# A change to a kernel

A Trainium2 kernel in Tile for eight cores. Each change is traced through the code before it is run; then its result is given, and at the end why.

## The reference

~~~python
import numpy as np
import jax
import jax.numpy as jnp
def _softmax(x, axis=-1):
    return jax.nn.softmax(x, axis=axis)
def _gelu(x):
    return jax.nn.gelu(x, approximate=True)
def _silu(x):
    return jax.nn.silu(x)
def _sigmoid(x):
    return jax.nn.sigmoid(x)
def _layernorm(x, axis=-1, eps=1e-05):
    m = jnp.mean(x, axis=axis, keepdims=True)
    v = jnp.var(x, axis=axis, keepdims=True)
    return (x - m) / jnp.sqrt(v + eps)
def _scatter_add(tgt, idx, src, axis=0):
    return tgt.at[idx].add(src)
def _segment_sum(src, seg, n):
    return jax.ops.segment_sum(src, seg, n)
kernel_name = 'mk_seq_preln_d1_jaxref_r8_f909ba'
def setup_float32(seed: int=0):
    np.random.seed(seed)
    _w = jnp.asarray
    def _L0_attn_setup():
        import jax, jax.numpy as jnp
        import numpy as np
        D_MODEL = 128
        N_HEADS = 16
        D_K = D_MODEL // N_HEADS
        B, S = (4, 256)
        key = jax.random.key(0)
        ks = jax.random.split(key, 9)
        sc = 1.0 / np.sqrt(D_MODEL)
        return {'x': jax.random.normal(ks[0], (B, S, D_MODEL), dtype=jnp.float32), 'Wq': jax.random.normal(ks[1], (D_MODEL, D_MODEL), dtype=jnp.float32) * sc, 'bq': jax.random.normal(ks[2], (D_MODEL,), dtype=jnp.float32) * 0.02, 'Wk': jax.random.normal(ks[3], (D_MODEL, D_MODEL), dtype=jnp.float32) * sc, 'bk': jax.random.normal(ks[4], (D_MODEL,), dtype=jnp.float32) * 0.02, 'Wv': jax.random.normal(ks[5], (D_MODEL, D_MODEL), dtype=jnp.float32) * sc, 'bv': jax.random.normal(ks[6], (D_MODEL,), dtype=jnp.float32) * 0.02, 'Wo': jax.random.normal(ks[7], (D_MODEL, D_MODEL), dtype=jnp.float32) * sc, 'bo': jax.random.normal(ks[8], (D_MODEL,), dtype=jnp.float32) * 0.02}
    _L0_attn_in = _L0_attn_setup()
    def _L0_ffn_setup():
        import jax, jax.numpy as jnp
        import numpy as np
        B, S, D, F, E = (8, 128, 128, 512, 8)
        EPS = 1e-05
        key = jax.random.key(0)
        ks = jax.random.split(key, 4)
        s = 0.02
        return {'input_features': jax.random.normal(ks[0], (B, S, D), jnp.float32), 'centroids': jax.random.normal(ks[1], (E, D), jnp.float32) * 0.1, 'ln_g': jnp.ones((E, D), jnp.float32), 'ln_b': jnp.zeros((E, D), jnp.float32), 'w1': jax.random.normal(ks[2], (E, D, F), jnp.float32) * s, 'b1': jnp.zeros((E, F), jnp.float32), 'w2': jax.random.normal(ks[3], (E, F, D), jnp.float32) * s, 'b2': jnp.zeros((E, D), jnp.float32)}
    _L0_ffn_in = _L0_ffn_setup()
    _d = {'L0_attn_x': _L0_attn_in['x'], 'L0_attn_Wq': _L0_attn_in['Wq'], 'L0_attn_bq': _L0_attn_in['bq'], 'L0_attn_Wk': _L0_attn_in['Wk'], 'L0_attn_bk': _L0_attn_in['bk'], 'L0_attn_Wv': _L0_attn_in['Wv'], 'L0_attn_bv': _L0_attn_in['bv'], 'L0_attn_Wo': _L0_attn_in['Wo'], 'L0_attn_bo': _L0_attn_in['bo'], 'L0_ffn_centroids': _L0_ffn_in['centroids'], 'L0_ffn_ln_g': _L0_ffn_in['ln_g'], 'L0_ffn_ln_b': _L0_ffn_in['ln_b'], 'L0_ffn_w1': _L0_ffn_in['w1'], 'L0_ffn_b1': _L0_ffn_in['b1'], 'L0_ffn_w2': _L0_ffn_in['w2'], 'L0_ffn_b2': _L0_ffn_in['b2']}
    _x0 = _d['L0_attn_x']
    _d['L0_attn_x'] = jax.random.normal(jax.random.fold_in(jax.random.key(0), 1), (4, 1024, 128), dtype=_x0.dtype)
    del _x0
    return _d
def reference_float32(L0_attn_x, L0_attn_Wq, L0_attn_bq, L0_attn_Wk, L0_attn_bk, L0_attn_Wv, L0_attn_bv, L0_attn_Wo, L0_attn_bo, L0_ffn_centroids, L0_ffn_ln_g, L0_ffn_ln_b, L0_ffn_w1, L0_ffn_b1, L0_ffn_w2, L0_ffn_b2):
    def _L0_attn_ref(x, Wq, bq, Wk, bk, Wv, bv, Wo, bo):
        import jax, jax.numpy as jnp
        import numpy as np
        D_MODEL = 128
        N_HEADS = 16
        D_K = D_MODEL // N_HEADS
        B, S = (4, 256)
        b, s, _ = x.shape
        q = (x @ Wq + bq).reshape(b, s, N_HEADS, D_K).transpose(0, 2, 1, 3)
        k = (x @ Wk + bk).reshape(b, s, N_HEADS, D_K).transpose(0, 2, 1, 3)
        v = (x @ Wv + bv).reshape(b, s, N_HEADS, D_K).transpose(0, 2, 1, 3)
        scores = jnp.einsum('bhqd,bhkd->bhqk', q, k) / jnp.sqrt(jnp.float32(D_K))
        attn = jax.nn.softmax(scores, axis=-1)
        out = jnp.einsum('bhqk,bhkd->bhqd', attn, v)
        out = out.transpose(0, 2, 1, 3).reshape(b, s, D_MODEL)
        return out @ Wo + bo
    def _L0_ffn_ref(input_features, centroids, ln_g, ln_b, w1, b1, w2, b2):
        import jax, jax.numpy as jnp
        import numpy as np
        B, S, D, F, E = (8, 128, 128, 512, 8)
        EPS = 1e-05
        x = input_features.reshape(-1, D)
        aff = jax.lax.stop_gradient(x @ centroids.T)
        eid = jnp.argmax(aff, axis=-1)
        alpha = jax.nn.sigmoid(jnp.sum(x * centroids[eid], axis=-1, keepdims=True))
        mu = jnp.mean(x, axis=-1, keepdims=True)
        var = jnp.mean((x - mu) ** 2, axis=-1, keepdims=True)
        xn = (x - mu) * jax.lax.rsqrt(var + EPS)
        xln = xn * ln_g[eid] + ln_b[eid]
        onehot = jax.nn.one_hot(eid, E, dtype=x.dtype)
        ffn = jnp.zeros_like(x)
        for e in range(E):
            h = jax.nn.relu(xln @ w1[e] + b1[e])
            ffn = ffn + onehot[:, e:e + 1] * (h @ w2[e] + b2[e])
        out = x + alpha * ffn
        return out.reshape(input_features.shape)
    x = L0_attn_x
    x = x + _L0_attn_ref(_layernorm(x, axis=-1), L0_attn_Wq, L0_attn_bq, L0_attn_Wk, L0_attn_bk, L0_attn_Wv, L0_attn_bv, L0_attn_Wo, L0_attn_bo)
    x = x + _L0_ffn_ref(_layernorm(x, axis=-1), L0_ffn_centroids, L0_ffn_ln_g, L0_ffn_ln_b, L0_ffn_w1, L0_ffn_b1, L0_ffn_w2, L0_ffn_b2)
    return x
_drawn_inputs = setup_float32
def setup_float32(seed=0):
    import zlib
    import numpy as np
    out = dict(_drawn_inputs(seed))
    spreads = {'L0_ffn_ln_g': (1.0, 0.6),
     'L0_ffn_ln_b': (0.0, 2.0),
     'L0_ffn_b1': (0.0, 0.638),
     'L0_ffn_b2': (0.0, 0.1)}
    factors = {'L0_attn_bq': 21.886, 'L0_attn_bk': 64.0}
    for name, (base, spread) in spreads.items():
        noise = np.random.default_rng([zlib.crc32(name.encode()), seed]).standard_normal(out[name].shape)
        drawn = base * np.exp(spread * noise) if base else spread * noise
        out[name] = jnp.asarray(drawn.astype(out[name].dtype))
    for name, factor in factors.items():
        out[name] = (out[name] * factor).astype(out[name].dtype)
    return out
def setup_inputs():
    return {k: jnp.asarray(v).astype(jnp.bfloat16) for k, v in setup_float32(0).items()}
def reference(**inputs):
    out = reference_float32(**{k: v.astype(jnp.float32) for k, v in inputs.items()})
    return jax.tree.map(lambda v: v.astype(jnp.bfloat16), out)
~~~

## The kernel

This version passes the check below. Lines that stand in the diff are not repeated here, as marked.

~~~python
import math
from concourse import mybir
import concourse.bass as bass
from concourse.masks import make_identity
F32 = mybir.dt.float32
BF = mybir.dt.bfloat16
AF = mybir.ActivationFunctionType
OP = mybir.AluOpType
# ... lines 9 to 14 stand in the diff
    nc = tc.nc
    out = outs[0]
# ... lines 17 to 159 stand in the diff
                        QT[32 * j:32 * j + 32, g, t * 128:(t + 1) * 128],
                        start=True, stop=True,
                    )
            ps = []
            for s in ss:
# ... lines 165 to 202 stand in the diff
                def s_w(e=e):
                    ps = msp.tile([128, 512], F32, tag="m", name="w1ps")
                    nc.tensor.matmul(ps[:], mln[:, e, :], w1[:, e, :], start=True, stop=False)
                    nc.tensor.matmul(ps[:], selc[:, e, :], b1r[:], start=False, stop=True)
                    nc.vector.tensor_copy(w1p[:, e, :], ps[:])
                yield s_w
        every = [cst.tile([128, 8, 128], BF, name=f"every{t}") for t in range(4)]
        mine = [cst.tile([128, 128], BF, name=f"mine{t}") for t in range(4)]
        class Post:
            def __init__(self, t, cc, tail=False):
                self.t, self.cc, self.tail = t, cc, tail
            def ps(self, shape, dt, name):
                if self.tail:
                    return scp.tile(shape, dt, tag="s", name=name)
                return msp.tile(shape, dt, tag="m", name=name)
            def outp(self):
                t = self.t
                ps = self.ps([128, 128], F32, "ops")
# ... lines 221 to 227 stand in the diff
                nc.vector.bn_aggr(m2[:], s6[:])
                ve = wk.tile([128, 2], F32, tag="ve", name="ve")
                nc.vector.tensor_scalar(ve[:, 0:1], m2[:, 1:2], EPS, None, op0=OP.add)
                nc.vector.tensor_scalar(ve[:, 1:2], m2[:, 1:2], 1.0 + EPS, EPS * EPS, op0=OP.mult, op1=OP.add)
                r2 = wk.tile([128, 2], F32, tag="r2", name="r2")
                if self.tail:
                    lv = wk.tile([128, 2], F32, tag="lv", name="lv")
                    nc.scalar.activation(lv[:], ve[:], AF.Ln)
                    nc.scalar.activation(r2[:], lv[:], AF.Exp, scale=-0.5)
                else:
                    nc.gpsimd.tensor_tensor(r2[:], ve[:], mhalf[:, 0:2], op=OP.pow)
# ... lines 239 to 245 stand in the diff
                nc.gpsimd.tensor_scalar(xs[:], x1[:], m2[:, 0:1], r2[:, 0:1], op0=OP.subtract, op1=OP.mult)
                nc.gpsimd.tensor_add(xs[:], xs[:], x1[:])
                self.xn, self.xs, self.rho, self.xb = xn, xs, rho, xb
            def tr(self):
                ps = self.ps([128, 128], F32, "xnps")
                nc.tensor.transpose(ps[:], self.xn[:], identf[:])
# ... lines 252 to 257 stand in the diff
                nc.tensor.matmul(ps[:], self.xnf[:], gT[:, 64:72], start=True, stop=True)
                af = wk.tile([128, 8], F32, tag="af", name="af")
                nc.vector.tensor_copy(af[:], ps[:])
                m8 = wk.tile([128, 8], F32, tag="m8", name="m8")
                i8 = wk.tile([128, 8], mybir.dt.uint32, tag="i8", name="i8")
                nc.vector.max_with_indices(out_max=m8[:], out_indices=i8[:], in_=af[:])
                i0 = wk.tile([128, 1], F32, tag="i0", name="i0")
                nc.vector.tensor_copy(i0[:], i8[:, 0:1])
# ... lines 266 to 274 stand in the diff
                ez = wk.tile([128, 1], F32, tag="ez", name="ez")
                nc.scalar.activation(ez[:], z[:], AF.Exp, scale=-1.0)
                nc.vector.tensor_scalar(ez[:], ez[:], 1.0, None, op0=OP.add)
                nc.vector.reciprocal(ez[:], ez[:])
# ... lines 279 to 284 stand in the diff
                nc.gpsimd.tensor_add(bt[:, 0:2, :], bt[:, 0:2, :], bt[:, 2:4, :])
                nc.gpsimd.tensor_add(bt[:, 0, :], bt[:, 0, :], bt[:, 1, :])
                nc.gpsimd.tensor_add(self.xs[:], self.xs[:], bt[:, 0, :])
            def xm(self, q):
                if q == 0:
                    self.xmt = wk.tile([128, NE, 128], BF, tag="xm", name="xm")
                    self.ht = wk.tile([128, 4, 128], BF, tag="ht", name="ht")
                ps = self.ps([128, 4, 128], F32, "xmps")
                nc.tensor.matmul(ps[:], self.xb[:], self.dm[:, 4 * q:4 * q + 4, :], start=True, stop=True)
                nc.vector.tensor_copy(self.xmt[:, 4 * q:4 * q + 4, :], ps[:])
            def h(self, f):
                ps = self.ps([128, 128], F32, "hps")
                for e in range(NE):
                    nc.tensor.matmul(ps[:], w1p[:, e, f * 128:(f + 1) * 128], self.xmt[:, e, :], start=(e == 0), stop=(e == NE - 1))
                nc.vector.tensor_scalar(self.ht[:, f, :], ps[:], 0.0, None, op0=OP.max)
            def y(self, q):
                ps = self.ps([128, 2, 128], F32, "yps")
                for f in range(4):
                    nc.tensor.matmul(ps[:], self.ht[:, f, :], w2[:, f, 2 * q:2 * q + 2, :], start=(f == 0), stop=(f == 3))
                self.comb(ps, 2 * q)
            def comb(self, ps, e0):
                for i in range(2):
                    e = e0 + i
# ... lines 308 to 319 stand in the diff
                    for f in range(4):
                        nc.tensor.matmul(ps[:, f, :], w1p[:, e, f * 128:(f + 1) * 128], xbt[:], start=True, stop=True)
                    ht = wk.tile([128, 4, 128], BF, tag=f"hd{e}", name="hd")
                    if e % 2 == 0:
                        nc.scalar.activation(ht[:], ps[:], AF.Relu)
                    else:
                        nc.vector.tensor_scalar(ht[:], ps[:], 0.0, None, op0=OP.max)
# ... lines 327 to 392 stand in the diff
~~~

## The check

Each version is built for the chip and then run in the instruction-level simulator with its race detector on. The run must end, and the outputs must be finite and agree with the reference within bounds. A version can fail by a data race, a semaphore race, a deadlock, NaN or inf, wrong values, a read of memory that it has not written, or a refusal by the build. The simulator fills memory that was never written with NaN and refuses most reads of bytes that still belong to an earlier tile. Tile gives a tile its slot at its first write; tiles of one tag take their slots in the order in which the code first writes them, while other ready work may be reordered; a deadlock over slots is found when the kernel is built.

## Change 1, to the kernel above

~~~diff
--- before.py
+++ after.py
@@ -9,6 +9,7 @@
 ET = mybir.EngineType
 EPS = 1e-5
 NE = 8
+ONES2 = 1.0019378662109375
 def input_shard_spec():
     return {"L0_attn_x": (("core_a", "core_b"), None, None)}
 def kernel(tc, ins, outs):
@@ -17,143 +18,184 @@
     x_in = ins["L0_attn_x"]
     with (
         tc.sbuf_pool(name="cst", bufs=1) as cst,
-        tc.sbuf_pool(name="pp", bufs=8) as pp,
+        tc.sbuf_pool(name="pp", bufs=14) as pp,
         tc.sbuf_pool(name="wk", bufs=2) as wk,
         tc.psum_pool(name="sc", bufs=3) as scp,
-        tc.psum_pool(name="pv", bufs=1) as pvp,
-        tc.psum_pool(name="ms", bufs=1) as msp,
+        tc.psum_pool(name="ms", bufs=2) as msp,
     ):
-        pid = nc.sync.partition_id()
-        half = pid % 2
-        xt = cst.tile([128, 8, 128], BF, name="xt")
-        wraw = {n: cst.tile([128, 128], BF, name="raw" + n) for n in ("Wq", "Wk", "Wv")}
-        brow = cst.tile([1, 2, 16, 32], BF, name="brow")
-        nc.vector.memset(brow[:], 0.0)
-        nc.vector.memset(brow[:, 1, :, 8:9], 1.0)
-        for n in ("Wk", "Wq"):
-            nc.scalar.dma_start(out=wraw[n][:], in_=ins["L0_attn_" + n][:, :])
-        nc.scalar.dma_start(out=brow[:, 1, :, 0:8], in_=ins["L0_attn_bk"][:].rearrange("(o h d) -> o h d", o=1, d=8))
-        nc.scalar.dma_start(out=brow[:, 0, :, 0:8], in_=ins["L0_attn_bq"][:].rearrange("(o h d) -> o h d", o=1, d=8))
-        nc.scalar.dma_start(out=wraw["Wv"][:], in_=ins["L0_attn_Wv"][:, :])
-        bvb = cst.tile([128, 16, 8], BF, name="bvb")
-        nc.scalar.dma_start(out=bvb[:].rearrange("p h d -> p (h d)"), in_=ins["L0_attn_bv"][:].partition_broadcast(128))
-        nc.sync.dma_start(out=xt[:, 0:4, :], in_=x_in[0, bass.ds(half * 512, 512), :].rearrange("(p t) d -> p t d", t=4))
-        nc.sync.dma_start(out=xt[:, 4:8, :], in_=x_in[0, bass.ds(512 - half * 512, 512), :].rearrange("(p t) d -> p t d", t=4))
-        nc.scalar.preload_act_table_set("natural_log_exp_and_others")
-        wqp = cst.tile([128, 16, 32], BF, name="wqp")
-        wkp = cst.tile([128, 16, 32], BF, name="wkp")
-        nc.vector.memset(wkp[:].bitcast(F32), 0.0)
-        nc.vector.memset(wqp[:].bitcast(F32), 0.0)
-        epst = cst.tile([128, 1], F32, name="epst")
-        nc.vector.memset(epst[:], EPS)
-        mhalf = cst.tile([128, 4], F32, name="mhalf")
-        nc.gpsimd.memset(mhalf[:], -0.5)
-        one1 = cst.tile([1, 1], BF, name="one1")
-        nc.vector.memset(one1[:], 1.0)
-        ident = cst.tile([128, 128], BF, name="ident")
-        make_identity(nc, ident[:])
-        vaug = cst.tile([128, 8, 16, 32], BF, name="vaug")
-        nc.gpsimd.memset(vaug[:], 1.0)
-        wop = cst.tile([128, 4, 128], BF, name="wop")
-        nc.gpsimd.memset(wop[:], 0.0)
-        gbc = cst.tile([128, 128], BF, name="gbc")
-        nc.gpsimd.memset(gbc[:], 0.0)
-        nc.sync.dma_start(out=gbc[0:8, :], in_=ins["L0_ffn_ln_g"][:, :])
-        nc.sync.dma_start(out=gbc[32:40, :], in_=ins["L0_ffn_ln_b"][:, :])
-        nc.sync.dma_start(out=gbc[64:72, :], in_=ins["L0_ffn_centroids"][:, :])
-        b1r = cst.tile([8, 512], BF, name="b1r")
-        nc.sync.dma_start(out=b1r[:], in_=ins["L0_ffn_b1"][:, :])
-        w1 = cst.tile([128, NE, 512], BF, name="w1")
-        w2 = cst.tile([128, 4, NE, 128], BF, name="w2")
-        for e in range(0, NE, 2):
-            nc.sync.dma_start(out=w1[:, e:e + 2, :], in_=ins["L0_ffn_w1"][e:e + 2, :, :].rearrange("e d f -> d e f"))
-        for j in range(4):
-            nc.sync.dma_start(
-                out=wop[32 * j:32 * j + 8, :, :],
-                in_=ins["L0_attn_Wo"][:, :].rearrange("(g j d) m -> j d g m", g=4, j=4)[j],
-            )
-        nc.sync.dma_start(out=wop[8:9, 0, :], in_=ins["L0_attn_bo"][:].rearrange("(o m) -> o m", o=1))
-        b2bc = cst.tile([128, NE, 128], BF, name="b2bc")
-        nc.sync.dma_start(out=b2bc[:].rearrange("p e m -> p (e m)"), in_=ins["L0_ffn_b2"][:, :].rearrange("e m -> (e m)").partition_broadcast(128))
-        for f in range(4):
-            nc.sync.dma_start(out=w2[:, f], in_=ins["L0_ffn_w2"][:, f * 128:(f + 1) * 128, :].rearrange("e f m -> f e m"))
-        iota8 = cst.tile([128, 8], F32, name="iota8")
-        nc.gpsimd.iota(iota8[:], pattern=[[1, 8]], base=0, channel_multiplier=0, allow_small_or_imprecise_dtypes=True)
-        identf = cst.tile([128, 128], F32, name="identf")
-        nc.gpsimd.tensor_copy(identf[:], ident[:])
-        ident3 = cst.tile([128, 128], BF, name="ident3")
-        lastr = cst.tile([128, 1], F32, name="lastr")
-        nc.gpsimd.tensor_copy(lastr[:], ident[:, 127:128])
-        nc.gpsimd.tensor_scalar(ident3[:], ident[:], lastr[:], None, op0=OP.subtract)
-        nc.gpsimd.memset(ident3[:, 127:128], 0.0)
-        selc = cst.tile([8, 8, 128], BF, name="selc")
-        nc.gpsimd.memset(selc[:], 0.0)
-        nc.gpsimd.tensor_copy(selc[:, :, 127:128].rearrange("k e o -> k (e o)"), ident[0:8, 0:8])
-        mln = cst.tile([128, NE, 128], BF, name="mln")
-        w1p = cst.tile([128, NE, 512], BF, name="w1p")
-        gT = cst.tile([128, 72], F32, name="gT")
-        xT = cst.tile([128, 1024], BF, name="xT")
-        QT = cst.tile([128, 4, 512], BF, name="QT")
-        KT = cst.tile([128, 4, 1024], BF, name="KT")
-        bcol = cst.tile([128, 8], F32, name="bcol")
-        xnb = [cst.tile([128, 128], BF, name=f"xnb{i}") for i in range(2)]
-        for i in range(2):
-            nc.gpsimd.memset(xnb[i][:, 127:128], 1.0)
-        st = cst.tile([128, 8, 6], F32, name="st")
-        mv = cst.tile([128, 8, 2], F32, name="mv")
-        rstd = cst.tile([128, 8], F32, name="rstd")
-        xh = cst.tile([128, 8, 128], BF, name="xh")
-        def prep_w(dst, n):
-            nc.vector.tensor_copy(dst[:, :, 0:8], wraw[n][:].rearrange("p (h d) -> p h d", d=8))
-        def ln_half(hf):
-            sl = slice(hf * 4, hf * 4 + 4)
-            for t in range(hf * 4, hf * 4 + 4):
-                nc.vector.bn_stats(st[:, t, :], xt[:, t, :])
-                nc.vector.bn_aggr(mv[:, t, :], st[:, t, :])
-            if hf == 0:
-                nc.scalar.activation(rstd[:, sl], mv[:, sl, 1], AF.Ln, bias=epst[:])
-                nc.scalar.activation(rstd[:, sl], rstd[:, sl], AF.Exp, scale=-0.5)
-            else:
-                nc.gpsimd.tensor_scalar(rstd[:, sl], mv[:, sl, 1], EPS, None, op0=OP.add)
-                nc.gpsimd.tensor_tensor(rstd[:, sl], rstd[:, sl], mhalf[:], op=OP.pow)
-            for t in range(hf * 4, hf * 4 + 4):
-                nc.vector.tensor_scalar(xh[:, t, :], xt[:, t, :], mv[:, t, 0:1], rstd[:, t:t + 1], op0=OP.subtract, op1=OP.mult)
-            if hf == 0:
-                tp = scp.tile([128, 512], BF, tag="s", name="tp")
-            else:
-                tp = msp.tile([128, 512], BF, tag="m", name="tp")
+        C = lambda shape, dt, name: cst.tile(shape, dt, name=name)
+        xt = C([128, 2, 2, 2, 128], BF, "xt")
+        xtf = xt[:].rearrange("p a h i d -> p (a h i) d")
+        xq = C([128, 2, 2, 128], BF, "xq")
+        wraw = {n: C([128, 128], BF, "raw" + n) for n in ("Wq", "Wk", "Wv")}
+        brow = C([1, 2, 16, 32], BF, "brow")
+        bvb = C([128, 16, 8], BF, "bvb")
+        wqp = C([128, 16, 32], BF, "wqp")
+        wkp = C([128, 16, 32], BF, "wkp")
+        epst = C([128, 1], F32, "epst")
+        mhalf = C([128, 4], F32, "mhalf")
+        one1 = C([1, 128], BF, "one1")
+        ident = C([128, 128], BF, "ident")
+        vaug = C([128, 8, 16, 32], BF, "vaug")
+        wop = C([128, 4, 128], BF, "wop")
+        gbc = C([128, 128], BF, "gbc")
+        b1r = C([8, 512], BF, "b1r")
+        w1 = C([128, NE, 512], BF, "w1")
+        w2 = C([128, 4, NE, 128], BF, "w2")
+        b2bc = C([128, NE, 128], BF, "b2bc")
+        iota8 = C([128, 8], F32, "iota8")
+        identf = C([128, 128], F32, "identf")
+        ident3 = C([128, 128], BF, "ident3")
+        lastr = C([128, 1], F32, "lastr")
+        selc = C([8, 8, 128], BF, "selc")
+        mln = C([128, NE, 128], BF, "mln")
+        w1p = C([128, NE, 512], BF, "w1p")
+        gT = C([128, 72], F32, "gT")
+        gTb = C([128, 8], BF, "gTb")
+        xT = C([128, 1024], BF, "xT")
+        QT = C([128, 4, 512], BF, "QT")
+        KT = C([128, 4, 1024], BF, "KT")
+        bcol = C([128, 8], F32, "bcol")
+        xnb = [C([128, 128], BF, f"xnb{i}") for i in range(2)]
+        xbt = C([128, 128], BF, "xbt")
+        st = C([128, 8, 6], F32, "st")
+        mv = C([128, 8, 2], F32, "mv")
+        rstd = C([128, 8], F32, "rstd")
+        nmr = C([128, 8], F32, "nmr")
+        xh = C([128, 8, 128], BF, "xh")
+        with tc.manual_schedule():
+            half_pe = nc.tensor.partition_id() % 2
+            half_pool = nc.gpsimd.partition_id() % 2
+            xv = x_in[0].rearrange("(h p a i) d -> a p h (i d)", h=2, a=2, i=2)
+            for a in range(2):
+                nc.sync.dma_start(out=xt[:, a].rearrange("p h i d -> p h (i d)"), in_=xv[a])
+            for n in ("Wk", "Wq"):
+                nc.scalar.dma_start(out=wraw[n][:], in_=ins["L0_attn_" + n][:, :])
+            nc.scalar.preload_act_table_set("natural_log_exp_and_others")
+            nc.gpsimd.memset(brow[:], 0.0)
+            nc.gpsimd.memset(brow[:, 1, :, 8:9], 1.0)
+            nc.sync.dma_start(out=brow[:, 1, :, 0:8], in_=ins["L0_attn_bk"][:].rearrange("(o h d) -> o h d", o=1, d=8))
+            nc.sync.dma_start(out=brow[:, 0, :, 0:8], in_=ins["L0_attn_bq"][:].rearrange("(o h d) -> o h d", o=1, d=8))
+            nc.sync.dma_start(out=wraw["Wv"][:], in_=ins["L0_attn_Wv"][:, :])
+            nc.sync.dma_start(out=bvb[:].rearrange("p h d -> p (h d)"), in_=ins["L0_attn_bv"][:].partition_broadcast(128))
+            make_identity(nc, ident[:])
+            nc.gpsimd.memset(one1[:], 1.0)
+            nc.gpsimd.memset(gbc[:], 0.0)
+            nc.sync.dma_start(out=gbc[0:8, :], in_=ins["L0_ffn_ln_g"][:, :])
+            nc.sync.dma_start(out=gbc[32:40, :], in_=ins["L0_ffn_ln_b"][:, :])
+            nc.sync.dma_start(out=gbc[64:72, :], in_=ins["L0_ffn_centroids"][:, :])
+            nc.sync.dma_start(out=b1r[:], in_=ins["L0_ffn_b1"][:, :])
+            for e in range(0, NE, 2):
+                nc.sync.dma_start(out=w1[:, e:e + 2, :], in_=ins["L0_ffn_w1"][e:e + 2, :, :].rearrange("e d f -> d e f"))
+            nc.gpsimd.memset(wop[:], 0.0)
+            for j in range(4):
+                nc.sync.dma_start(
+                    out=wop[32 * j:32 * j + 8, :, :],
+                    in_=ins["L0_attn_Wo"][:, :].rearrange("(g j d) m -> j d g m", g=4, j=4)[j],
+                )
+            nc.sync.dma_start(out=wop[8:9, 0, :], in_=ins["L0_attn_bo"][:].rearrange("(o m) -> o m", o=1))
+            nc.sync.dma_start(out=b2bc[:].rearrange("p e m -> p (e m)"), in_=ins["L0_ffn_b2"][:, :].rearrange("e m -> (e m)").partition_broadcast(128))
+            for f in range(4):
+                nc.sync.dma_start(out=w2[:, f], in_=ins["L0_ffn_w2"][:, f * 128:(f + 1) * 128, :].rearrange("e f m -> f e m"))
+            nc.gpsimd.memset(vaug[:].bitcast(F32), ONES2)
+            nc.gpsimd.memset(mhalf[:], -0.5)
+            nc.gpsimd.tensor_copy(lastr[:], ident[:, 127:128])
+            nc.gpsimd.tensor_scalar(ident3[:], ident[:], lastr[:], None, op0=OP.subtract)
+            nc.gpsimd.memset(ident3[:, 127:128], 0.0)
+            nc.gpsimd.memset(selc[:].bitcast(F32), 0.0)
+            nc.gpsimd.tensor_copy(selc[:, :, 127:128].rearrange("k e o -> k (e o)"), ident[0:8, 0:8])
+            nc.gpsimd.tensor_copy(identf[:], ident[:])
+            nc.gpsimd.iota(iota8[:], pattern=[[1, 8]], base=0, channel_multiplier=0, allow_small_or_imprecise_dtypes=True)
+            for i in range(2):
+                nc.gpsimd.memset(xnb[i][:, 127:128], 1.0)
+            nc.gpsimd.tensor_copy(xq[:], xt[:, :, bass.ds(half_pool, 1), :, :].rearrange("p a h i d -> p a (h i) d"))
+            nc.vector.memset(epst[:], EPS)
+            nc.vector.memset(wkp[:].bitcast(F32), 0.0)
+            nc.vector.memset(wqp[:].bitcast(F32), 0.0)
+            nc.vector.memset(xbt[:], 1.0)
+            def prep_w(dst, n):
+                nc.vector.tensor_copy(dst[:, :, 0:8], wraw[n][:].rearrange("p (h d) -> p h d", d=8))
+            def stats(i):
+                nc.vector.bn_stats(st[:, i, :], xtf[:, i, :])
+            def aggr(i):
+                nc.vector.bn_aggr(mv[:, i, :], st[:, i, :])
+            def norm(i):
+                nc.vector.tensor_scalar(xh[:, i, :], xtf[:, i, :], mv[:, i, 0:1], rstd[:, i:i + 1], op0=OP.subtract, op1=OP.mult)
+            bp = msp.tile([128, 8], F32, tag="m", name="bp")
+            for i in range(8):
+                nc.tensor.matmul(bp[:, i:i + 1], brow[:].rearrange("o a h d -> o (a h d)")[:, i * 128:(i + 1) * 128], one1[:, 0:1], start=(i == 0), stop=True, skip_group_check=True)
+            prep_w(wkp, "Wk")
+            stats(0)
+            stats(1)
+            aggr(0)
+            stats(2)
+            aggr(1)
+            stats(3)
+            aggr(2)
+            aggr(3)
+            nc.scalar.activation(rstd[:, 0:4], mv[:, 0:4, 1], AF.Ln, bias=epst[:])
+            nc.scalar.activation(rstd[:, 0:4], rstd[:, 0:4], AF.Exp, scale=-0.5)
+            prep_w(wqp, "Wq")
+            nc.vector.tensor_copy(bcol[:], bp[:])
+            nc.vector.scalar_tensor_tensor(nmr[:, 2:4], mv[:, 2:4, 0], -1.0, rstd[:, 2:4], op0=OP.mult, op1=OP.mult)
+            norm(0)
+            norm(1)
+            for i in (2, 3):
+                nc.scalar.activation(xh[:, i, :], xtf[:, i, :], AF.Identity, scale=rstd[:, i:i + 1], bias=nmr[:, i:i + 1])
+            tp = scp.tile([128, 512], BF, tag="s", name="tp")
             for i in range(4):
-                nc.tensor.transpose(tp[:, i * 128:(i + 1) * 128], xh[:, hf * 4 + i, :], ident[:])
-            nc.vector.tensor_copy(xT[:, hf * 512:(hf + 1) * 512], tp[:])
-        wqf = wqp[:].rearrange("p h d -> p (h d)")
-        wkf = wkp[:].rearrange("p h d -> p (h d)")
-        def evac_bias(dst, src, b, eng):
-            if eng == "act":
-                nc.scalar.activation(dst, src, AF.Identity, bias=b)
-            else:
+                nc.tensor.transpose(tp[:, i * 128:(i + 1) * 128], xh[:, i, :], ident[:])
+            nc.vector.tensor_copy(xT[:, 0:256], tp[:, 0:256])
+            nc.scalar.copy(xT[:, 256:512], tp[:, 256:512])
+            wqf = wqp[:].rearrange("p h d -> p (h d)")
+            wkf = wkp[:].rearrange("p h d -> p (h d)")
+            xTv = xT[:].rearrange("p (a h n) -> p a h n", a=2, h=2)
+            def bias_add(dst, src, b):
                 nc.vector.tensor_scalar(dst, src, b, None, op0=OP.add)
-        def proj_q(g, pool, tag, eng):
-            ps = pool.tile([128, 512], F32, tag=tag, name="qps")
-            nc.tensor.matmul(ps[:], wqf[:, g * 128:(g + 1) * 128], xT[:, 0:512], start=True, stop=True)
-            evac_bias(QT[:, g, :], ps[:], bcol[:, g:g + 1], eng)
-        def proj_k(g, hf, pool, tag, eng):
-            ps = pool.tile([128, 512], F32, tag=tag, name="kps")
-            nc.tensor.matmul(ps[:], wkf[:, g * 128:(g + 1) * 128], xT[:, hf * 512:(hf + 1) * 512], start=True, stop=True)
-            evac_bias(KT[:, g, hf * 512:(hf + 1) * 512], ps[:], bcol[:, 4 + g:5 + g], eng)
-        def proj_v(hf, pool, tag):
-            ps = pool.tile([128, 4, 16, 8], F32, tag=tag, name="vps")
+            kps = scp.tile([128, 512], F32, tag="s", name="kps")
+            nc.tensor.matmul(kps[:], wkf[:, 0:128], xT[:, 0:512], start=True, stop=True)
+            qps = scp.tile([128, 256], F32, tag="s", name="qps")
+            nc.tensor.matmul(qps[:], wqf[:, 0:128], xTv[:, 0, bass.ds(half_pe, 1), :], start=True, stop=True)
+            bias_add(KT[:, 0, 0:256], kps[:, 0:256], bcol[:, 4:5])
+            nc.scalar.activation(KT[:, 0, 256:512], kps[:, 256:512], AF.Identity, bias=bcol[:, 4:5])
+            bias_add(QT[:, 0, 0:256], qps[:], bcol[:, 0:1])
+        def proj_q(g, a):
+            ps = msp.tile([128, 256], F32, tag="m", name="qps")
+            nc.tensor.matmul(ps[:], wqf[:, g * 128:(g + 1) * 128], xTv[:, a, bass.ds(half_pe, 1), :], start=True, stop=True)
+            bias_add(QT[:, g, a * 256:(a + 1) * 256], ps[:], bcol[:, g:g + 1])
+        def proj_k(g, a):
+            ps = msp.tile([128, 512], F32, tag="m", name="kps")
+            nc.tensor.matmul(ps[:], wkf[:, g * 128:(g + 1) * 128], xT[:, a * 512:(a + 1) * 512], start=True, stop=True)
+            bias_add(KT[:, g, a * 512:(a + 1) * 512], ps[:], bcol[:, 4 + g:5 + g])
+        def ln_b():
+            for i in range(4, 8):
+                stats(i)
+                aggr(i)
+            nc.gpsimd.tensor_scalar(rstd[:, 4:8], mv[:, 4:8, 1], EPS, None, op0=OP.add)
+            nc.gpsimd.tensor_tensor(rstd[:, 4:8], rstd[:, 4:8], mhalf[:], op=OP.pow)
+        def ln_c():
+            for i in range(4, 8):
+                norm(i)
+            tp = msp.tile([128, 512], BF, tag="m", name="tp")
             for i in range(4):
-                nc.tensor.matmul(ps[:, i].rearrange("p h d -> p (h d)"), xT[:, (hf * 4 + i) * 128:(hf * 4 + i + 1) * 128], wraw["Wv"][:], start=True, stop=True)
+                nc.tensor.transpose(tp[:, i * 128:(i + 1) * 128], xh[:, 4 + i, :], ident[:])
+            nc.vector.tensor_copy(xT[:, 512:1024], tp[:])
+        def proj_v(a):
+            ps = msp.tile([128, 4, 16, 8], F32, tag="m", name="vps")
+            for i in range(4):
+                nc.tensor.matmul(ps[:, i].rearrange("p h d -> p (h d)"), xT[:, (a * 4 + i) * 128:(a * 4 + i + 1) * 128], wraw["Wv"][:], start=True, stop=True)
             nc.vector.tensor_tensor(
-                vaug[:, hf * 4:hf * 4 + 4, :, 0:8], ps[:],
+                vaug[:, a * 4:a * 4 + 4, :, 0:8], ps[:],
                 bvb[:].unsqueeze(1).to_broadcast([128, 4, 16, 8]), op=OP.add)
         sc_scale = 1.0 / math.sqrt(8.0)
-        def scores(r):
-            t, g, hf = r // 8, (r // 2) % 4, r % 2
+        order = [(0, g, a) for a in range(2) for g in range(4)]
+        order += [(t, g, a) for t in range(1, 4) for g in range(4) for a in range(2)]
+        P = {}
+        def scores(t, g, a):
             ss = [scp.tile([128, 2, 512], F32, tag="s", name="s") for _ in range(2)]
             for u in range(4):
                 for j in range(4):
-                    kt = hf * 4 + u
+                    kt = a * 4 + u
                     nc.tensor.matmul(
                         ss[j // 2][:, j % 2, u * 128:(u + 1) * 128],
                         KT[32 * j:32 * j + 32, g, kt * 128:(kt + 1) * 128],
@@ -165,38 +207,35 @@
                 p = pp.tile([128, 2, 512], BF, tag="p", name="p")
                 nc.scalar.activation(p[:], s[:], AF.Exp, scale=sc_scale)
                 ps.append(p)
-            return ps
-        cur = {}
+            P[(t, g, a)] = ps
         obs = {}
-        def pv(r, ps):
-            t, g, hf = r // 8, (r // 2) % 4, r % 2
-            if hf == 0:
-                cur["o"] = pvp.tile([128, 128], F32, tag="o", name="o")
-            o = cur["o"]
-            for u in range(4):
-                for j in range(4):
-                    nc.tensor.matmul(
-                        o[32 * j:32 * j + 32, :], vaug[:, hf * 4 + u, 4 * g + j, :],
-                        ps[j // 2][:, j % 2, u * 128:(u + 1) * 128],
-                        start=(hf == 0 and u == 0), stop=(hf == 1 and u == 3),
-                    )
-            if hf == 1:
-                ot = wk.tile([128, 4, 32], F32, tag="ot", name="ot")
-                nc.vector.transpose(ot[:].rearrange("p a d -> p (a d)"), o[:])
-                rc = wk.tile([128, 4], F32, tag="rc", name="rc")
-                nc.vector.reciprocal(rc[:], ot[:, :, 8])
-                on = wk.tile([128, 4, 32], BF, tag="on", name="on")
-                nc.vector.tensor_tensor(on[:], ot[:], rc[:].unsqueeze(2).to_broadcast([128, 4, 32]), op=OP.mult)
-                ob = wk.tile([128, 128], BF, tag=f"ob{g}", name="ob")
-                nc.vector.transpose(ob[:], on[:].rearrange("p a d -> p (a d)"))
-                obs[(t, g)] = ob
+        def pv(t, g):
+            o = msp.tile([128, 128], F32, tag="m", name="o")
+            for a in range(2):
+                ps = P.pop((t, g, a))
+                for u in range(4):
+                    for j in range(4):
+                        nc.tensor.matmul(
+                            o[32 * j:32 * j + 32, :], vaug[:, a * 4 + u, 4 * g + j, :],
+                            ps[j // 2][:, j % 2, u * 128:(u + 1) * 128],
+                            start=(a == 0 and u == 0), stop=(a == 1 and u == 3),
+                        )
+            ot = wk.tile([128, 4, 32], F32, tag="ot", name="ot")
+            nc.vector.transpose(ot[:].rearrange("p a d -> p (a d)"), o[:])
+            rc = wk.tile([128, 4], F32, tag="rc", name="rc")
+            nc.vector.reciprocal(rc[:], ot[:, :, 8])
+            on = wk.tile([128, 4, 32], BF, tag="on", name="on")
+            nc.vector.tensor_tensor(on[:], ot[:], rc[:].unsqueeze(2).to_broadcast([128, 4, 32]), op=OP.mult)
+            ob = wk.tile([128, 128], BF, tag=f"ob{g}", name="ob")
+            nc.vector.transpose(ob[:], on[:].rearrange("p a d -> p (a d)"))
+            obs[(t, g)] = ob
         def setup_slices():
             def s_gbc():
                 ps = msp.tile([128, 128], BF, tag="m", name="gps")
                 nc.tensor.transpose(ps[:], gbc[:], ident[:])
                 nc.vector.tensor_copy(gT[:], ps[:, 0:72])
-                for e in range(NE):
-                    nc.gpsimd.tensor_scalar(mln[:, e, :], ident3[:], gT[:, e:e + 1], None, op0=OP.mult)
+                nc.vector.tensor_copy(gTb[:], ps[:, 0:8])
+                nc.gpsimd.tensor_tensor(mln[:], ident3[:].unsqueeze(1).to_broadcast([128, NE, 128]), gTb[:].unsqueeze(2).to_broadcast([128, NE, 128]), op=OP.mult)
                 nc.gpsimd.tensor_copy(mln[:, :, 127:128].rearrange("p e o -> p (e o)"), gT[:, 32:40])
             yield s_gbc
             for e in range(NE):
@@ -221,7 +260,7 @@
                 for g in range(4):
                     nc.tensor.matmul(ps[:], obs[(t, g)][:], wop[:, g, :], start=(g == 0), stop=(g == 3))
                 x1 = wk.tile([128, 128], F32, tag="x1", name="x1")
-                nc.vector.tensor_tensor(x1[:], ps[:], xt[:, t, :], op=OP.add)
+                nc.vector.tensor_tensor(x1[:], ps[:], xq[:, t // 2, t % 2, :], op=OP.add)
                 s6 = wk.tile([128, 6], F32, tag="s6", name="s6")
                 nc.vector.bn_stats(s6[:], x1[:])
                 m2 = wk.tile([128, 2], F32, tag="m2", name="m2")
@@ -239,7 +278,8 @@
                 xn = wk.tile([128, 128], F32, tag="xn", name="xn")
                 nc.vector.tensor_scalar(xn[:], x1[:], m2[:, 0:1], r2[:, 1:2], op0=OP.subtract, op1=OP.mult)
                 xb = xnb[t % 2]
-                nc.gpsimd.tensor_copy(xb[:, 0:127], xn[:, 0:127])
+                if not self.tail:
+                    nc.gpsimd.tensor_copy(xb[:, 0:127], xn[:, 0:127])
                 rho = wk.tile([128, 1], F32, tag="rho", name="rho")
                 nc.vector.scalar_tensor_tensor(rho[:], ve[:, 1:2], r2[:, 0:1], r2[:, 1:2], op0=OP.mult, op1=OP.mult)
                 xs = wk.tile([128, 128], F32, tag="xs", name="xs")
@@ -252,6 +292,8 @@
                 xnf = wk.tile([128, 128], F32, tag="xnf", name="xnf")
                 nc.vector.tensor_copy(xnf[:], ps[:])
                 self.xnf = xnf
+                if self.tail:
+                    nc.scalar.copy(xbt[0:127, :], ps[0:127, :])
             def route(self):
                 t = self.t
                 ps = self.ps([128, 8], F32, "afps")
@@ -266,9 +308,10 @@
                 oh = wk.tile([128, 8], F32, tag="oh", name="oh")
                 nc.vector.tensor_scalar(oh[:], iota8[:], i0[:], None, op0=OP.is_equal)
                 if not self.tail:
+                    ohb = wk.tile([128, 8], BF, tag="ohb", name="ohb")
+                    nc.vector.tensor_copy(ohb[:], oh[:])
                     dm = wk.tile([128, NE, 128], BF, tag="dm", name="dm")
-                    for e in range(NE):
-                        nc.gpsimd.tensor_scalar(dm[:, e, :], ident[:], oh[:, e:e + 1], None, op0=OP.mult)
+                    nc.vector.tensor_tensor(dm[:], ident[:].unsqueeze(1).to_broadcast([128, NE, 128]), ohb[:].unsqueeze(2).to_broadcast([128, NE, 128]), op=OP.mult)
                     self.dm = dm
                 z = wk.tile([128, 1], F32, tag="z", name="z")
                 nc.vector.tensor_scalar(z[:], m8[:, 0:1], self.rho[:], -80.0, op0=OP.mult, op1=OP.max)
@@ -279,6 +322,8 @@
                 am = wk.tile([128, 8], F32, tag="am", name="am")
                 nc.vector.tensor_scalar(am[:], oh[:], ez[:], None, op0=OP.mult)
                 self.am = am
+                if self.tail:
+                    return
                 bt = wk.tile([128, NE, 128], F32, tag="bt", name="bt")
                 nc.gpsimd.tensor_tensor(bt[:], b2bc[:], am[:].unsqueeze(2).to_broadcast([128, NE, 128]), op=OP.mult)
                 nc.gpsimd.tensor_add(bt[:, 0:4, :], bt[:, 0:4, :], bt[:, 4:8, :])
@@ -308,12 +353,12 @@
                     dst = mine[self.t] if e == NE - 1 else self.xs
                     nc.vector.scalar_tensor_tensor(dst[:], ps[:, i, :], self.am[:, e:e + 1], self.xs[:], op0=OP.mult, op1=OP.add)
                 if e0 == NE - 2:
-                    self.cc.remote_dma_broadcast_einops(every[self.t][:], mine[self.t][:], remote_sem=self.cc.sems[self.t], repeat="R p f -> S p R f")
+                    cc, t = self.cc, self.t
+                    cc.remote_dma_broadcast_einops(every[t][:], mine[t][:], remote_sem=cc.sems[t], repeat="R p f -> S p R f")
+                    cc.wait_inc(cc.sems[t], 16, acquire=[every[t][:]])
+                    nc.sync.dma_start(out=oview[:, 0:4, t, :], in_=every[t][:, 0:4, :])
+                    (nc.scalar if self.tail else nc.sync).dma_start(out=oview[:, 4:8, t, :], in_=every[t][:, 4:8, :])
             def dense(self):
-                ps = self.ps([128, 128], BF, "xtps")
-                nc.tensor.transpose(ps[:], self.xb[:], ident[:])
-                xbt = wk.tile([128, 128], BF, tag="xbt", name="xbt")
-                nc.scalar.copy(xbt[:], ps[:])
                 hts = []
                 for e in range(NE):
                     ps = self.ps([128, 4, 128], F32, "hps")
@@ -327,66 +372,57 @@
                     hts.append(ht)
                 for q in range(4):
                     ps = self.ps([128, 2, 128], F32, "yps")
+                    nc.tensor.matmul(ps[:], one1[:], b2bc[0:1, 2 * q:2 * q + 2, :], start=True, stop=False, skip_group_check=True)
                     for i in range(2):
                         e = 2 * q + i
                         for f in range(4):
-                            nc.tensor.matmul(ps[:, i, :], hts[e][:, f, :], w2[:, f, e, :], start=(f == 0), stop=(f == 3))
+                            nc.tensor.matmul(ps[:, i, :], hts[e][:, f, :], w2[:, f, e, :], start=False, stop=(f == 3), skip_group_check=True)
                     self.comb(ps, 2 * q)
         oview = out[:, :, :].rearrange("b (h p t) d -> p (b h) t d", h=2, t=4)
-        def emit_out(t, cc):
-            cc.wait_inc(cc.sems[t], 16, acquire=[every[t][:]])
-            nc.sync.dma_start(out=oview[:, 0:4, t, :], in_=every[t][:, 0:4, :])
-            nc.sync.dma_start(out=oview[:, 4:8, t, :], in_=every[t][:, 4:8, :])
-        prep_w(wkp, "Wk")
-        prep_w(wqp, "Wq")
-        bp = msp.tile([128, 8], F32, tag="m", name="bp")
-        for i in range(8):
-            nc.tensor.matmul(bp[:, i:i + 1], brow[:].rearrange("o a h d -> o (a h d)")[:, i * 128:(i + 1) * 128], one1[:], start=(i == 0), stop=True, skip_group_check=True)
-        nc.vector.tensor_copy(bcol[:], bp[:])
-        ln_half(0)
-        proj_k(0, 0, scp, "s", "dve")
-        proj_q(0, scp, "s", "act")
         with tc.collective(replica_groups=[list(range(8))], shared_outs=[e[:] for e in every], sems=4) as cc:
-            with tc.manual_schedule(engines={ET.PE}):
-                todo = {r: [] for r in range(0, 40)}
-                def at(r, *fns):
-                    todo[r].extend(fns)
-                at(0, lambda: ln_half(1), lambda: proj_k(0, 1, msp, "m", "dve"), lambda: proj_v(0, msp, "m"))
-                at(1, lambda: proj_k(1, 0, msp, "m", "dve"), lambda: proj_q(1, msp, "m", "dve"))
-                at(2, lambda: proj_v(1, msp, "m"), lambda: proj_k(1, 1, msp, "m", "dve"))
-                at(3, lambda: proj_k(2, 0, msp, "m", "dve"), lambda: proj_q(2, msp, "m", "dve"))
-                at(4, lambda: proj_k(2, 1, msp, "m", "dve"), lambda: proj_k(3, 0, msp, "m", "dve"))
-                at(5, lambda: proj_q(3, msp, "m", "dve"), lambda: proj_k(3, 1, msp, "m", "dve"))
+            with tc.manual_schedule(engines={ET.PE, ET.Activation}):
+                todo = {k: [] for k in range(0, 40)}
+                def at(k, *fns):
+                    todo[k].extend(fns)
+                L = lambda f, *a: (lambda: f(*a))
+                at(0, L(proj_k, 1, 0), L(proj_q, 1, 0), ln_b)
+                at(1, L(proj_k, 2, 0), L(proj_q, 2, 0), ln_c)
+                at(2, L(proj_k, 3, 0), L(proj_q, 3, 0), L(proj_k, 0, 1))
+                at(3, L(proj_v, 0), L(proj_k, 1, 1))
+                at(4, L(proj_k, 2, 1), L(proj_v, 1))
+                at(5, L(proj_k, 3, 1), L(proj_q, 0, 1))
+                at(6, L(proj_q, 1, 1))
+                at(7, L(proj_q, 2, 1))
+                at(8, L(proj_q, 3, 1))
                 sl = list(setup_slices())
                 at(6, sl[0])
-                for e in range(NE):
-                    at(7 + e, sl[1 + e])
+                for e, k in enumerate([9, 10, 10, 11, 12, 12, 13, 14]):
+                    at(k, sl[1 + e])
+                for g in range(4):
+                    todo[6 + g].insert(0, L(pv, 0, g))
+                    for t in range(1, 4):
+                        todo[8 * t + 2 * g + 3].insert(0, L(pv, t, g))
                 posts = [Post(t, cc) for t in range(3)] + [Post(3, cc, True)]
-                base = [10, 18, 26]
-                for t in range(3):
-                    P, b = posts[t], base[t]
-                    if t < 2:
-                        plan = [(0, P.outp), (1, P.tr), (2, P.route), (4, lambda P=P: P.xm(0)), (5, lambda P=P: P.xm(1))]
-                        plan += [(6 + f, lambda P=P, f=f: P.h(f)) for f in range(4)]
-                        plan += [(10 + q, lambda P=P, q=q: P.y(q)) for q in range(4)]
-                    else:
-                        plan = [(0, P.outp), (1, P.tr), (1, P.route), (3, lambda P=P: P.xm(0)), (3, lambda P=P: P.xm(1))]
-                        plan += [(4 + f // 2, lambda P=P, f=f: P.h(f)) for f in range(4)]
-                        plan += [(6 + q // 2, lambda P=P, q=q: P.y(q)) for q in range(4)]
-                    for k, fn in plan:
-                        at(b + k, fn)
-                pst = {}
-                for r in range(0, 34):
-                    if r < 32:
-                        pst[r] = scores(r)
-                    if r >= 2:
-                        pv(r - 2, pst.pop(r - 2))
-                    for fn in todo[r]:
+                def place(p, b, plan):
+                    for k, names in plan.items():
+                        for nm in names.split():
+                            f = getattr(p, nm.rstrip("0123456789"))
+                            at(b + k, L(f, int(nm[-1])) if nm[-1].isdigit() else f)
+                place(posts[0], 10, {0: "outp", 2: "tr", 3: "route", 5: "xm0", 6: "xm1", 7: "h0", 8: "h1 h2", 9: "h3", 10: "y0 y1", 11: "y2", 12: "y3"})
+                place(posts[1], 18, {0: "outp", 2: "tr", 3: "route", 5: "xm0", 6: "xm1 h0", 7: "h1", 8: "h2 h3", 9: "y0", 10: "y1 y2", 11: "y3"})
+                place(posts[2], 26, {0: "outp", 2: "tr", 3: "route", 5: "xm0", 6: "xm1 h0 h1"})
+                for k in range(0, 33):
+                    if k < 32:
+                        scores(*order[k])
+                    for fn in todo[k]:
                         fn()
-                P = posts[3]
-                P.outp()
-                P.tr()
-                P.route()
-                P.dense()
-            for t in range(4):
-                emit_out(t, cc)
+                p2, p3 = posts[2], posts[3]
+                pv(3, 3)
+                p2.h(2)
+                p2.h(3)
+                p3.outp()
+                for q in range(4):
+                    p2.y(q)
+                p3.tr()
+                p3.route()
+                p3.dense()
~~~

### Trace

1. Hunks in order.
- Constant `ONES2`.
- Pools: `pp` 8 to 14 slots, `pv` gone, `ms` 1 to 2 slots.
- Prologue rewritten under `tc.manual_schedule()`: `xt` as [128,2,2,2,128], new `xq`, `gTb`, `xbt`, `nmr`, `one1` of 128 columns, dynamic slices with `half_pe` and `half_pool`.
- Projections by `a`, all later ones on tag "m"; `scores(t, g, a)` keeps its tiles in `P`.
- `pv(t, g)` does both halves on tag "m".
- `mln` and `dm` built by one broadcast multiply each.
- Post: reads `xq`; the tail skips `xb` and `bt`, writes `xbt`, and adds b2 by a matmul.
- `comb` now waits and stores the output; the last half goes out on the ACT queue.
- The plan: ACT also in manual order, new rounds.

2. Space. Tag "s" is [128,2,512] F32, 4096 B, two banks, times 3 = 6 banks. Tag "m" is at most 2048 B, one bank, times 2. The total is 8, as before (6+1+1). In SBUF `pp` grows by 6 × 2048 B = 12 KiB; the constants sum to roughly 80 KiB, `wk` to about 45 KiB and `pp` to 28 KiB, far below the 208 KiB that the Trainium skill's SBUF page gives as usable. Closed.

3. Does the new token layout agree with itself? `"(h p a i) d -> a p h (i d)"` gives row = 512h + 4p + 2a + i. `xtf` index is 4a + 2h + i, so `xT` holds block (a,h,i). K and V both use block `a * 4 + u`, so keys pair with values. For queries `xTv[:, a, bass.ds(half_pe, 1), :]` selects 256 columns i·128+p, landing at `QT[:, g, a*256...]`, hence t = 2a+i and row = 512·half + 4p + t. The output view `"b (h p t) d -> p (b h) t d"` has the same formula, and `xq[:, t // 2, t % 2, :]` is the same token. Softmax sums over all eight blocks, so key order is free. Closed.

4. Are the dynamic operands usable? `half_pe` comes from the PE's own `partition_id`, and `half_pool` from Pool's; each is used only on its engine. For `xq`, the size-1 h and i merge (strides 256 and 128), which is regular. The matmul operand is [128,1,256] against an output of [128,256]: 256 columns each, only a unit dimension more. Whether the builder compares ranks is not printed, so this is a residual risk, not a finding.

5. `ONES2`: bf16 1.0 is 0x3F80, so the word is 0x3F803F80. As fp32 that is 1 + 16256/8388608 = 1.0019378662109375. The constant matches exactly.

6. Prologue in program order: can the queues block one another? SP: the `xt` loads come first, then the `brow` loads wait for Pool's first memsets; Pool waits for SP only at the `xq` copy, after every memset that SP's loads need (`brow`, `gbc`, `wop`). PE: the `bp` matmuls wait for `brow` and `one1`, neither depending on PE. DVE: `nmr` waits for ACT's `rstd`, which waits for `aggr(3)`, earlier on DVE. ACT's Identity for blocks 2 and 3 waits for `nmr`; transposes follow; both halves of `tp` and of `kps` are read by DVE and ACT, same-bank pairs that Tile serializes. Tags: `tp`, `kps`, `qps` take the three "s" slots and all are drained inside the block. No cycle.

7. Normalisation of blocks 2 and 3: x·rstd + (−mean·rstd) equals (x−mean)·rstd. `nmr[:, 2:4]` is the only part read, and it is written. Closed.

8. Are KT, QT, vaug ready for each round? Round 0 uses g=0, a=0 from the prologue. `proj_k(1,0)` and `proj_q(1,0)` follow in round 0 for round 1; g=3 is made in round 2 for round 3. The second half of `xT` comes from `ln_c` in round 1, `proj_k(0,1)` in round 2, read in round 4; g=1,2,3 are made in rounds 3,4,5 and read in 5,6,7. V is complete after round 4; the first `pv` is in round 6. `proj_q(·,1)` in rounds 5 to 8 serves t=2 from round 16. Every read has an earlier writer.

9. Do 14 `p` slots suffice, ACT now being in order? After `scores` of round 6 there are 7 × 2 = 14 live tiles, exactly full. `pv(0,0)` is inserted first in `todo[6]` and takes rounds 0 and 4, leaving 10. Round 7: 12, then 8. Round 8: 10, then 6. Round 9: 8, then 4. Middle, t=1: round 11 has 8, and `pv(1,0)` at 8+0+3 leaves 4. Exp of round 7 waits for `pv(0,0)`, which needs exp of round 4, earlier on ACT, and precedes round 7 on PE. Even strict rotation works: round 7 reuses round 0's slots. No deadlock.

10. Last trip: `pv(3,3)` is put in `todo[33]`, but the loop ends at 32; it is called explicitly afterwards, once. `posts[2]` ends at 26+6 = 32, inside the loop; h2, h3 and all y follow by hand. Names such as `"xm1"` parse to `xm` and 1. Nothing is dropped or doubled.

11. `outp` of t=0 at 10 follows `pv(0,3)` at 9; 18 follows 17; 26 follows 25. The `ob{g}` slots of an older t are released by its `outp` before a third is needed. `xs`: post 1 ends at 29, so when `p3.outp` writes its `xs`, only post 2's is live: two slots hold. `xm` and `ht`: post 0 ends at 22, post 1 starts at 23. Closed.

12. ACT order against slots: `ez` in a `route` at round k follows the exps of k and waits for work issued on PE before scores k+1. PE's "s" slots need only exps ahead of `ez`. Tag "m" tiles are used one at a time. No cycle.

13. `mln`: gbc is bf16, so `gTb` is exact, and column 127 is overwritten afterwards by `gT[:, 32:40]`. GpSimd reads only SBUF. `dm` multiplies bf16 identity by 0/1, with inputs starting at partition 0. Same values as before.

14. Tail. Who writes `xbt`? Rows 0–126 by `nc.scalar.copy` from the transposed `xn`, row 127 by the prologue memset of 1.0, which stands for the removed `xb` column of ones. Only t=3 uses it. `dense` no longer binds a local `xbt`, so the name reaches the constant tile.

15. b2 in the tail: `one1` [1,128] against `b2bc[0:1, 2q:2q+2, :]` starts the bank over all 256 columns and 128 partitions. The later matmuls use `start=False`, so by the Trainium skill's PSUM page they add where the bit is set. `am` then scales y+b2, which replaces the skipped `bt` sum. Right once, not twice.

16. Collective: `comb` sends, then `wait_inc(cc.sems[t], 16)` with `acquire` on `every[t]`, then the stores. One wait per semaphore, same count as before; each core runs the same order, and send t precedes wait t. The ACT store of t=3 is last on its queue and reads the acquired tile. How `wait_inc` binds to an engine is not printed; the acquire over the whole tile is what orders both stores. No fault seen.

17. Weighing: no failure was found. The riskiest new accesses are the PE operand with a runtime slice, closed by `half_pe` being read on `nc.tensor`, and the exactly full `p` pool, closed by `todo[6 + g].insert(0, L(pv, 0, g))`. The remaining doubt is the builder's view of the unit dimension and the earlier wait. The forecast is a pass.

Verdict before the run: it passes the check (chance of passing: 80 in 100).

### Result

The version passed the check.

## Why change 1 passed

A near version gave wrong values:

~~~text
AssertionError: relative error 4.721593e-02 > 2e-2
assert 0.047215927622821174 < 0.02
~~~

From that version to this one:

~~~diff
--- before.py
+++ after.py
@@ -10,5 +10,5 @@
 EPS = 1e-5
 NE = 8
-ONES2 = 1.001945495605469
+ONES2 = 1.0019378662109375
 def input_shard_spec():
     return {"L0_attn_x": (("core_a", "core_b"), None, None)}
~~~

The most fragile point is the fill of `vaug`, now written as `nc.gpsimd.memset(vaug[:].bitcast(F32), ONES2)`: one fp32 word must carry two bf16 ones. `ONES2 = 1.0019378662109375` is 1 + 16256/8388608, the word 0x3F803F80, so both halves are 0x3F80, bf16 1.0.

`proj_v` overwrites columns 0 to 7 only. Column 8 keeps the fill, and `pv` uses it as the softmax denominator: `nc.vector.reciprocal(rc[:], ot[:, :, 8])`.

The near version differs only in this constant. 1.001945495605469 is 64 units of 2^-23 larger, 1 + 16320/8388608, the word 0x3F803FC0. Its low half is 0x3FC0, bf16 1.5. Column 8 is even, hence a low half, so every denominator grows 1.5 times and each head's output shrinks to two thirds. The bias row is unhurt, because column 8 divided by itself stays 1. All values stay finite and ordered, so the only symptom is the message's relative error 4.721593e-02 against 2e-2.

The rule comes from the code: a fill through a wider view must hold the intended narrow pattern in each half. The kernel before the change was protected by `nc.gpsimd.memset(vaug[:], 1.0)` in bf16.

On a chip. No chip run of this version is shown, and a pass in the simulator leaves that open.

The trace in hindsight. The forecast was right. Step 5 decided it, expanding 0x3F803F80 and finding an exact match, though it did not name the dependent read of column 8 and step 17 left the constant out of its riskiest accesses. Steps 4 and 16 rested on unprinted builder behaviour. The pass settles, for build and simulator, the unit dimension in the runtime slice. The moved `wait_inc` is closed by a settled fact: it executes nothing and holds no engine, while the stores reading `every[t]`, named in `acquire=`, wait for the count of 16. The slot counts of step 9, full at 14 and then 12, 10 and 8 before each release, recount correctly.

To carry over. When a bf16 fill is rewritten as an fp32 memset through `bitcast`, expand the constant to its 32-bit word, check both 16-bit halves, and find which untouched columns are read later, such as a softmax denominator.
